# # Attention scores: causal masking moved from TensorE accumulation and fused with the row maximum in one VectorE pass, with the matching semaphores

A Trainium2 kernel in raw Bass, reviewed for correctness before it was run.

## The reference

~~~python
import numpy as np
import jax
import jax.numpy as jnp
def _softmax(x, axis=-1):
    return jax.nn.softmax(x, axis=axis)
def _gelu(x):
    return jax.nn.gelu(x, approximate=True)
def _silu(x):
    return jax.nn.silu(x)
def _sigmoid(x):
    return jax.nn.sigmoid(x)
def _layernorm(x, axis=-1, eps=1e-05):
    m = jnp.mean(x, axis=axis, keepdims=True)
    v = jnp.var(x, axis=axis, keepdims=True)
    return (x - m) / jnp.sqrt(v + eps)
def _scatter_add(tgt, idx, src, axis=0):
    return tgt.at[idx].add(src)
def _segment_sum(src, seg, n):
    return jax.ops.segment_sum(src, seg, n)
kernel_name = 'mk_xattn_ffn_d1_seqx_r4_0b0915'
def setup_inputs(seed: int=0):
    np.random.seed(seed)
    _w = jnp.asarray
    def _rec_inputs():
        import jax
        import jax.numpy as jnp
        _rk = jax.random.key(seed)
        x = -0.0002928 + 1 * jax.random.normal(jax.random.fold_in(_rk, 1), (16, 128, 256), jnp.float32)
        _lenS = 128 - jax.random.randint(jax.random.fold_in(_rk, 7), (16,), 0, max(1, 128 // 4) + 1, jnp.int32)
        _lenS2 = 128 - jax.random.randint(jax.random.fold_in(_rk, 8), (16,), 0, max(1, 128 // 4) + 1, jnp.int32)
        _ctx_1024P = jax.random.normal(jax.random.fold_in(_rk, 11), (16, 16, 256), jnp.float32)
        _ctx_1024c = jax.random.dirichlet(jax.random.fold_in(_rk, 511), 0.3 * jnp.ones((16,), jnp.float32), (16, 128))
        _ctx_1024t = jnp.einsum('bsk,bkd->bsd', _ctx_1024c, _ctx_1024P)
        _ctx_1024t = _ctx_1024t * jax.lax.rsqrt(jnp.mean(jnp.square(_ctx_1024t)) + 1e-12) * 0.953939
        ctx_1024 = -1.39393e-06 + 0.999914 * (_ctx_1024t + 0.3 * jax.random.normal(jax.random.fold_in(_rk, 611), (16, 128, 256), jnp.float32))
        return (x, ctx_1024)
    x, ctx_1024 = _rec_inputs()
    def _L0_xattn_setup():
        import jax, jax.numpy as jnp
        import numpy as np
        N_HEADS = 16
        EMBED = 256
        HEAD_DIM = EMBED // N_HEADS
        key = jax.random.key(seed)
        ks = jax.random.split(key, 11)
        B, S, E = (2, 512, EMBED)
        s = 1.0 / np.sqrt(E)
        return {'q': jax.random.normal(ks[0], (B, S, E), jnp.float32), 'k': jax.random.normal(ks[1], (B, S, E), jnp.float32), 'v': jax.random.normal(ks[2], (B, S, E), jnp.float32), 'Wq': jax.random.normal(ks[3], (E, E), jnp.float32) * s, 'bq': jax.random.normal(ks[4], (E,), jnp.float32) * s, 'Wk': jax.random.normal(ks[5], (E, E), jnp.float32) * s, 'bk': jax.random.normal(ks[6], (E,), jnp.float32) * s, 'Wv': jax.random.normal(ks[7], (E, E), jnp.float32) * s, 'bv': jax.random.normal(ks[8], (E,), jnp.float32) * s, 'Wp': jax.random.normal(ks[9], (E, E), jnp.float32) * s, 'bp': jax.random.normal(ks[10], (E,), jnp.float32) * s}
    _L0_xattn_all = _L0_xattn_setup()
    _L0_xattn_in = {k: v for k, v in _L0_xattn_all.items() if k in ('Wq', 'bq', 'Wk', 'bk', 'Wv', 'bv', 'Wp', 'bp')}
    del _L0_xattn_all
    def _L0_ffn_setup():
        import jax, jax.numpy as jnp
        import numpy as np
        B, S, N_EMBD = (4, 1024, 256)
        HIDDEN = 4 * N_EMBD
        M_BITS_FC = 3
        M_BITS_PROJ = 3
        BLOCK_K = 32
        def block_quant(v, m_bits, bk):
            *lead, K = v.shape
            vb = v.reshape(*lead, K // bk, bk)
            amax = jnp.max(jnp.abs(vb), axis=-1, keepdims=True)
            tiny = jnp.asarray(2.0 ** (-126), v.dtype)
            e = jnp.floor(jnp.log2(jnp.maximum(amax, tiny)))
            scale = jnp.exp2(e - m_bits)
            q = jnp.round(vb / scale) * scale
            q = vb + jax.lax.stop_gradient(q - vb)
            return q.reshape(v.shape)
        def lowprec_linear(x, w, b, m_bits, bk):
            xq = block_quant(x, m_bits, bk)
            wq = block_quant(w, m_bits, bk)
            return jnp.einsum('bsk,nk->bsn', xq, wq) + b
        key = jax.random.key(seed)
        k0, k1, k2 = jax.random.split(key, 3)
        x = jax.random.normal(k0, (B, S, N_EMBD), jnp.float32)
        w_fc = jax.random.normal(k1, (HIDDEN, N_EMBD), jnp.float32) * (1.0 / np.sqrt(N_EMBD))
        b_fc = jnp.zeros((HIDDEN,), jnp.float32)
        w_proj = jax.random.normal(k2, (N_EMBD, HIDDEN), jnp.float32) * (1.0 / np.sqrt(HIDDEN))
        b_proj = jnp.zeros((N_EMBD,), jnp.float32)
        return {'x': x, 'w_fc': w_fc, 'b_fc': b_fc, 'w_proj': w_proj, 'b_proj': b_proj}
    _L0_ffn_all = _L0_ffn_setup()
    _L0_ffn_in = {k: v for k, v in _L0_ffn_all.items() if k in ('w_fc', 'b_fc', 'w_proj', 'b_proj')}
    del _L0_ffn_all
    return {'x': x, 'ctx_1024': ctx_1024, 'L0_xattn_Wq': _L0_xattn_in['Wq'], 'L0_xattn_bq': _L0_xattn_in['bq'], 'L0_xattn_Wk': _L0_xattn_in['Wk'], 'L0_xattn_bk': _L0_xattn_in['bk'], 'L0_xattn_Wv': _L0_xattn_in['Wv'], 'L0_xattn_bv': _L0_xattn_in['bv'], 'L0_xattn_Wp': _L0_xattn_in['Wp'], 'L0_xattn_bp': _L0_xattn_in['bp'], 'L0_ffn_w_fc': _L0_ffn_in['w_fc'], 'L0_ffn_b_fc': _L0_ffn_in['b_fc'], 'L0_ffn_w_proj': _L0_ffn_in['w_proj'], 'L0_ffn_b_proj': _L0_ffn_in['b_proj']}
def reference(x, ctx_1024, L0_xattn_Wq, L0_xattn_bq, L0_xattn_Wk, L0_xattn_bk, L0_xattn_Wv, L0_xattn_bv, L0_xattn_Wp, L0_xattn_bp, L0_ffn_w_fc, L0_ffn_b_fc, L0_ffn_w_proj, L0_ffn_b_proj):
    import jax
    import jax.numpy as jnp
    def _L0_xattn_ref(q, k, v, Wq, bq, Wk, bk, Wv, bv, Wp, bp):
        import jax, jax.numpy as jnp
        import numpy as np
        N_HEADS = 16
        EMBED = 256
        HEAD_DIM = EMBED // N_HEADS
        B, Sq, E = q.shape
        Skv = k.shape[1]
        qh = q @ Wq.T + bq
        kh = k @ Wk.T + bk
        vh = v @ Wv.T + bv
        qh = qh.reshape(B, N_HEADS, Sq, HEAD_DIM)
        kh = kh.reshape(B, N_HEADS, Skv, HEAD_DIM)
        vh = vh.reshape(B, N_HEADS, Skv, HEAD_DIM)
        scale = 1.0 / jnp.sqrt(jnp.float32(HEAD_DIM))
        scores = jnp.einsum('bhqd,bhkd->bhqk', qh, kh) * scale
        causal = jnp.triu(jnp.ones((Sq, Sq), bool), k=1)
        scores = jnp.where(causal, -jnp.inf, scores)
        attn = jax.nn.softmax(scores, axis=-1)
        out = jnp.einsum('bhqk,bhkd->bhqd', attn, vh)
        out = out.reshape(B, Sq, E)
        return out @ Wp.T + bp
    def _L0_ffn_ref(x, w_fc, b_fc, w_proj, b_proj):
        import jax, jax.numpy as jnp
        import numpy as np
        B, S, N_EMBD = (4, 1024, 256)
        HIDDEN = 4 * N_EMBD
        M_BITS_FC = 3
        M_BITS_PROJ = 3
        BLOCK_K = 32
        def block_quant(v, m_bits, bk):
            *lead, K = v.shape
            vb = v.reshape(*lead, K // bk, bk)
            amax = jnp.max(jnp.abs(vb), axis=-1, keepdims=True)
            tiny = jnp.asarray(2.0 ** (-126), v.dtype)
            e = jnp.floor(jnp.log2(jnp.maximum(amax, tiny)))
            scale = jnp.exp2(e - m_bits)
            q = jnp.round(vb / scale) * scale
            q = vb + jax.lax.stop_gradient(q - vb)
            return q.reshape(v.shape)
        def lowprec_linear(x, w, b, m_bits, bk):
            xq = block_quant(x, m_bits, bk)
            wq = block_quant(w, m_bits, bk)
            return jnp.einsum('bsk,nk->bsn', xq, wq) + b
        h = lowprec_linear(x, w_fc, b_fc, M_BITS_FC, BLOCK_K)
        h = jax.nn.gelu(h, approximate=False)
        return lowprec_linear(h, w_proj, b_proj, M_BITS_PROJ, BLOCK_K)
    x = x + _L0_xattn_ref(_layernorm(x, axis=-1), ctx_1024, ctx_1024, L0_xattn_Wq, L0_xattn_bq, L0_xattn_Wk, L0_xattn_bk, L0_xattn_Wv, L0_xattn_bv, L0_xattn_Wp, L0_xattn_bp)
    x = x + _L0_ffn_ref(_layernorm(x, axis=-1), L0_ffn_w_fc, L0_ffn_b_fc, L0_ffn_w_proj, L0_ffn_b_proj)
    return x
_drawn_inputs = setup_inputs
def setup_inputs(seed=0):
    import zlib
    import numpy as np
    out = dict(_drawn_inputs(seed))
    spreads = {'L0_ffn_b_fc': (0.0, 0.1), 'L0_ffn_b_proj': (0.0, 0.1)}
    factors = {}
    for name, (base, spread) in spreads.items():
        noise = np.random.default_rng([zlib.crc32(name.encode()), seed]).standard_normal(out[name].shape)
        drawn = base * np.exp(spread * noise) if base else spread * noise
        out[name] = jnp.asarray(drawn.astype(out[name].dtype))
    for name, factor in factors.items():
        out[name] = (out[name] * factor).astype(out[name].dtype)
    return out
~~~

## The kernel before

This version passed the check below.

Parts that the change does not touch are left out, as marked.

~~~python
from contextlib import ExitStack
import concourse.bass as bass
from concourse import mybir
B, S, E = 16, 128, 256
NH, HD = 16, 16
HID, BLK, MBITS = 1024, 32, 3
P = 128
RPH = S // NH
NJ = E // HD
NPAIR = B // 2
PT = 2 * S
KC = E // P
EPS = 1e-5
BIG = 1e30
SCALE = HD ** -0.5
TINY = 2.0 ** -126
MAGIC = 1.5 * 2.0 ** (23 - MBITS)
NG, NM = 4, 4
NW = 4
def build_program(nc, x, ctx, Wq, bq, Wk, bk, Wv, bv, Wp, bp, w_fc, b_fc, w_proj, b_proj, out):
    f32, bf16, i32 = mybir.dt.float32, mybir.dt.bfloat16, mybir.dt.int32
    ALU, ACT, AX = mybir.AluOpType, mybir.ActivationFunctionType, mybir.AxisListType
    x_v = x.rearrange("b s e -> s b e")
    ctx_v = ctx.rearrange("b s e -> s b e")
    out_v = out.rearrange("b s e -> s b e")
    es = ExitStack()
    with es:
        def sb(name, shape, dt=f32):
            return es.enter_context(nc.sbuf_tensor(name, shape, dt))
        def sem(name):
            return es.enter_context(nc.semaphore(name))
        ident_f = sb("ident_f", [P, P])
        ident_b = sb("ident_b", [P, P], bf16)
        ones_b = sb("ones_b", [65, P], bf16)
        mask_q = sb("mask_q", [P, 2, P], bf16)
        col_i = sb("col_i", [P, P], i32)
        col_f = sb("col_f", [P, P])
        colt_i = sb("colt_i", [P, P], i32)
        colt_f = sb("colt_f", [P, P])
        row_i = sb("row_i", [P, 1], i32)
        row_lo = sb("row_lo", [P, 1], i32)
        row_hi = sb("row_hi", [P, 1], i32)
        row_f = sb("row_f", [P, 1])
        rlo_f = sb("rlo_f", [P, 1])
        rhi_f = sb("rhi_f", [P, 1])
        rowt_f = sb("rowt_f", [P, 1])
        neg_half = sb("neg_half", [P, 2])
        tick = sb("tick", [P, 1])
# ... lines 49 to 52 left out
        BP, BF, BO, BN = 0, E, E + HID, 2 * E + HID
# ... lines 54 to 66 left out
        X = sb("X", [P, B, E])
        XQ = sb("XQ", [P, B, E], bf16)
# ... lines 69 to 77 left out
        QS = [sb(f"QS{n}", [P, NJ // KC * P]) for n in range(2)]
        KS = [sb(f"KS{n}", [P, NJ // KC * P]) for n in range(2)]
        QC = [sb(f"QC{n}", [P, 2 * NM, P]) for n in range(2)]
        VS = [sb(f"VS{n}", [P, NJ // KC * P // 2]) for n in range(2)]
# ... lines 82 to 108 left out
        h_amax = sb("h_amax", [P, HID // BLK])
        h_exp = sb("h_exp", [P, HID // BLK])
        h_mag = [sb(f"h_mag{n}", [P, HID // BLK]) for n in range(2)]
        hqT = [sb(f"hqT{n}", [P, HID // P, P], bf16) for n in range(2)]
        res = [m[:, 0:E] for m in full[0:2]]
        s_banks = es.enter_context(nc.psum_tensor("s_banks", [P, NG, 512], f32))
        bank = [s_banks[:, n, :] for n in range(NG)]
        bank += [es.enter_context(nc.psum_tensor(f"bank{n}", [P, 512], f32)) for n in range(4, 8)]
        t_bank, work0, work1, out_b = bank[4:8]
        down_b, exp_b = bank[6], bank[7]
        names = """x0_in x1_in x_in c0_in c1_in wq_in wk_in wv_in wp_in bias_in brow_in fc_in pj_in
            iota v1_set qs_set warm perm_set row_cast col_cast row_bits wT_in wT_out wp_permuted b_parts b_moved ones_set
            bn1 ag1 eps1 pow1 xn_ready tx_done tx_copied tc_done tc_copied
            proj_done proj_copied q_stacked k_stacked v_stacked q_apart bias_scaled
            s_done max_done exp_done pt_done pt_copied av_done v_done v_copied
            o_copied o_moved lden_done rden_done newton onrm_done y_done y_copied
            bn2 ag2 eps2 pow2 xn2_done amax2 exp2 mag2 round2 xq_done
            w_amax_done w_exp_done w_mag_done w_round fc_ready wtr_done wtr_copied
            tq_done tq_copied f1_done gelu_done h_amax_done h_exp_done h_mag_done h_round hq_done
            th_done th_copied f2_done f2_copied res_done stored0 stored1""".split()
        sm = {n: sem(n) for n in names}
        def quant_exp(eng, dst, src):
            return eng.tensor_scalar(dst.bitcast(i32), src.bitcast(i32), 0x7F800000, None, ALU.bitwise_and)
        def quant_mag(eng, dst, src):
            return eng.tensor_scalar(dst, src, TINY, MAGIC, ALU.max, ALU.mult)
        LAST_OUT = 5
        def hid_b(par):
            return s_banks[:, 2 * par:2 * par + 2, :]
        def apart():
            nc.vector.memset(tick[:, :], 0.0)
# ... lines 139 to 168 left out
        def _(sp):
# ... lines 170 to 173 left out
            with nc.allow_non_contiguous_dma(reason="biases, one element per partition"):
                for t, bb in enumerate((bk, bq, bv)):
                    for c in range(KC):
                        sp.dma_start(bias[:, t, c:c + 1],
                                     bb.rearrange("(j c d o) -> c d j o", c=KC, d=HD, o=1)[c]).then_inc(sm["bias_in"], 16)
            sp.dma_start(wp_rows[:, :, :], Wp.rearrange("(a p) e -> p a e", p=P)).then_inc(sm["wp_in"], 16)
            for bb, at, w in ((bp, BP, E), (b_fc, BF, HID), (b_proj, BO, E)):
                sp.dma_start(b_rows[at // P:(at + w) // P, :], bb.rearrange("(r n) -> r n", n=P)).then_inc(sm["brow_in"], 16)
            def stack_rows(p, par, t):
                to, arrived = ((KS, sm["k_stacked"]), (QS, sm["q_stacked"]))[t]
                sp.wait_ge(sm["proj_copied"], 3 * p + t + 1)
                for g in range(NG):
                    if p or t == 0 or g == NG - 1:
                        sp.dma_start(to[par][32 * g:32 * g + HD, :], full[t][:, g * P:(g + 1) * P])\
                          .then_inc(arrived, 16)
            def stack_values(p, par):
                sp.wait_ge(sm["proj_copied"], 3 * p + 3)
                for n in range(2 * NG):
                    sp.dma_start(VS[par][HD * n:HD * n + HD, :], full[2][:, n * 64:(n + 1) * 64])\
                      .then_inc(sm["v_stacked"], 16)
            def load_ctx(p, par):
                sp.wait_ge(sm["tc_done"], p + 1)
                sp.dma_start(cbuf[par][:, :, :], ctx_v[:, bass.ds(2 * p + 4, 2), :]).then_inc(sm[f"c{par}_in"], 16)
            stack_rows(0, 0, 0)
            sp.wait_ge(sm["qs_set"], 2)
            stack_rows(0, 0, 1)
            stack_values(0, 0)
            load_ctx(0, 0)
            load_ctx(1, 1)
            sp.wait_ge(sm["ones_set"], 3)
            sp.wait_ge(sm["b_parts"], 4)
            for n in range(3):
                sp.dma_start(bpart[32 * n:32 * n + 1, :], b_part[n][:, :]).then_inc(sm["b_moved"], 16)
            sp.dma_start(fc_rows[:, :, :], w_fc.rearrange("(a p) e -> p a e", p=P)).then_inc(sm["fc_in"], 16)
            sp.dma_start(pj_rows[:, :, :], w_proj.rearrange("(a p) e -> p a e", p=P)).then_inc(sm["pj_in"], 16)
            def move_out(p):
                sp.wait_ge(sm["o_copied"], 2 * p + 2)
                if p:
                    sp.wait_ge(sm["onrm_done"], p)
                for g in range(NG):
                    for n in range(2):
                        lo = 32 * g + HD * n
                        sp.dma_start(oden[n][:, g, :, :, :].rearrange("p c b x -> p (c b x)"),
                                     oT[lo:lo + HD, :, :, :, :].rearrange("p j b k r -> p (j b k r)"))\
                          .then_inc(sm["o_moved"], 16)
            def step(i, par, first, last):
                if not last:
                    if not first:
                        sp.wait_ge(sm["s_done"], NW * i)
                    stack_rows(i + 1, 1 - par, 0)
                if not first:
                    move_out(i - 1)
                if not last:
                    if not first:
                        sp.wait_ge(sm["q_apart"], i)
                    stack_rows(i + 1, 1 - par, 1)
                    if not first:
                        sp.wait_ge(sm["v_done"], i)
                    stack_values(i + 1, 1 - par)
                if i < NPAIR - 4:
# ... lines 234 to 237 left out
            def tile(t, par, first, last):
                sp.wait_ge(sm["res_done"], t + 1)
                sp.dma_start(out_v[:, bass.ds(t, 1), :], res[par]).then_inc(sm[f"stored{par}"], 16)
            tiles(sp, tile)
            for par in range(2):
                sp.wait_ge(sm[f"stored{par}"], 8 * B)
        @block.scalar
        def _(act):
# ... lines 246 to 248 left out
            act.dma_start(cbuf[1][:, :, :], ctx_v[:, 2:4, :]).then_inc(sm["c1_in"], 16)
            def copy_proj(p, t):
                act.wait_ge(sm["proj_done"], 3 * p + t + 1)
                if type(p) is not int or p:
                    stacked, n_dma = ((sm["k_stacked"], NG), (sm["q_stacked"], NG), (sm["v_stacked"], 2 * NG))[t]
                    act.wait_ge(stacked, 16 * n_dma * p)
                for c in range(KC):
                    src = proj_bank(p, t)[:, c * PT:(c + 1) * PT]
                    if t < 2:
                        ins = nc.scalar.activation(
                            full[t][:, :].rearrange("p (g n c r) -> p c g n r", g=NG, n=2 * NM, c=KC)[:, c],
                            src.rearrange("p (g n r) -> p g n r", g=NG, n=2 * NM), ACT.Identity,
                            bias=(bias_q[:, c:c + 1] if t else bias[:, t, c:c + 1]), scale=(SCALE if t else 1.0))
                    else:
                        for b in range(2):
                            ins = nc.scalar.activation(
                                full[t][:, :].rearrange("p (g b c r m) -> p b c g r m", g=NG, b=2, c=KC,
                                                        r=RPH)[:, b, c],
                                src.rearrange("p (g b m r) -> p b g r m", g=NG, r=RPH, b=2)[:, b],
                                ACT.Identity, bias=bias[:, t, c:c + 1])
                ins.then_inc(sm["proj_copied"], 1)
            def copy_tx(p):
                act.wait_ge(sm["tx_done"], p + 1)
                if p:
                    act.wait_ge(sm["proj_done"], 3 * p - 1)
                nc.scalar.copy(xnT[:, :, :].rearrange("p k t -> p (k t)"), x_bank(p)[:, :]).then_inc(sm["tx_copied"], 1)
            def copy_tc(p):
                act.wait_ge(sm["tc_done"], p + 1)
                if p:
                    act.wait_ge(sm["proj_done"], 3 * p)
                nc.scalar.copy(cT[:, :, :].rearrange("p k t -> p (k t)"), c_bank(p)[:, :]).then_inc(sm["tc_copied"], 1)
            def copy_v(i, par):
                act.wait_ge(sm["v_done"], i + 1)
                if i > 1:
                    act.wait_ge(sm["av_done"], NW * (i - 1))
                nc.scalar.copy(V1[par][:, :, :, :, 0:HD].rearrange("p m g b d -> p (m g b) d"),
                              work1[:, :].rearrange("p (h d) -> p h d", d=HD)).then_inc(sm["v_copied"], 1)
# ... lines 286 to 295 left out
            act.wait_ge(sm["bias_in"], 16 * 6)
            copy_proj(0, 0)
            copy_wT(2)
            act.wait_ge(sm["bias_scaled"], 1)
            copy_proj(0, 1)
            act.wait_ge(sm["proj_copied"], 2)
            act.wait_ge(sm["qs_set"], 1)
            for g in range(NG - 1):
                act.dma_start(QS[0][32 * g:32 * g + HD, :], full[1][:, g * P:(g + 1) * P]).then_inc(sm["q_stacked"], 16)
            copy_proj(0, 2)
            copy_tc(1)
            def exps(k):
                act.wait_ge(sm["max_done"], k + 1)
                if k >= 4:
                    act.wait_ge(sm["pt_done"], k - 3)
                for u in range(2):
                    for s in range(2):
                        ins = nc.scalar.activation(prob[:, k % 4, u, s, :],
                                                   s_banks[:, 2 * (k % 2) + u, s * P:(s + 1) * P],
                                                   ACT.Exp, bias=negm[:, k % 4, u, s:s + 1])
                ins.then_inc(sm["exp_done"], 1)
            def invert(p):
                act.wait_ge(sm["o_moved"], 128 * p + 128)
                if p:
                    act.wait_ge(sm["onrm_done"], p)
                nc.scalar.activation(lden[:, :], oden[1][:, :, :, :, :].rearrange("p g c b t -> p (g c b t)"),
                                     ACT.Ln).then_inc(sm["lden_done"], 1)
                act.wait_ge(sm["lden_done"], p + 1)
                nc.scalar.activation(rden[:, :], lden[:, :], ACT.Exp, scale=-1.0).then_inc(sm["rden_done"], 1)
            def copy_tq(t, par):
                act.wait_ge(sm["tq_done"], t + 1)
                if t == 0:
# ... lines 328 to 337 left out
            def copy_out(i, b):
                act.wait_ge(sm["av_done"], NW * i + 2 * b + 2)
                if b == 0:
                    act.wait_ge(sm["o_moved"], 128 * i)
# ... lines 342 to 414 left out
        def _(pool):
            nc.gpsimd.iota(col_i[:, :], pattern=[[1, P]], base=0, channel_multiplier=0).then_inc(sm["iota"], 1)
            nc.gpsimd.iota(colt_i[:, :], pattern=[[1, NJ], [NJ, RPH]], base=0, channel_multiplier=0).then_inc(sm["iota"], 1)
            nc.gpsimd.iota(row_i[:, :], pattern=[[0, 1]], base=0, channel_multiplier=1).then_inc(sm["iota"], 1)
            nc.gpsimd.memset(neg_half[:, :], -0.5).then_inc(sm["ones_set"], 1)
            nc.gpsimd.memset(ones_b[:, :], 1.0).then_inc(sm["ones_set"], 1)
            def power1(p):
                pool.wait_ge(sm["eps1"], p + 1)
                nc.gpsimd.tensor_tensor(rs1[:, :], ve1[:, :], neg_half[:, :], ALU.pow).then_inc(sm["pow1"], 1)
            def power2(p):
                pool.wait_ge(sm["eps2"], p + 1)
                nc.gpsimd.tensor_tensor(rs2[:, :], ve2[:, :], neg_half[:, :], ALU.pow).then_inc(sm["pow2"], 1)
            def round_rows(p):
                pool.wait_ge(sm["round2"], p + 1)
                nc.gpsimd.tensor_tensor(XQ[:, bass.ds(2 * p, 2), :].rearrange("p b (k c) -> p (b k) c", c=BLK),
                                        blocks(xr2[:, :, :].rearrange("p b e -> p (b e)")),
                                        spread(x_mag[:, :], 2 * E // BLK), ALU.subtract).then_inc(sm["xq_done"], 1)
            pool.wait_ge(sm["ones_set"], 1)
            power1(0)
            pool.wait_ge(sm["xn_ready"], 2)
            for n in range(2):
                nc.gpsimd.memset(QS[n][:, :], 0.0).then_inc(sm["qs_set"], 1)
            nc.gpsimd.memset(bpart[:, :], 0.0).then_inc(sm["ones_set"], 1)
            for n in range(2):
                nc.gpsimd.memset(V1[n][:, :, :, :, HD:2 * HD], 1.0).then_inc(sm["v1_set"], 1)
            power1(1)
            def queries_apart(p, par):
                pool.wait_ge(sm["q_stacked"], 16 * NG * (p + 1))
                if p > 1:
                    pool.wait_ge(sm["s_done"], NW * (p - 1))
                nc.gpsimd.tensor_copy(QC[par][:, :, :].rearrange("p n (j w) -> p n j w", j=NJ // KC),
                                      QS[par][:, :].rearrange("p (j n w) -> p n j w", j=NJ // KC, n=2 * NM))\
                    .then_inc(sm["q_apart"], 1)
            by_group = [m.rearrange("p (g n t) -> p g n t", g=NG, n=2 * KC)
                        for m in (oden[0][:, :, :, :, :].rearrange("p g c b t -> p (g c b t)"),
                                  oden[1][:, :, :, :, :].rearrange("p g c b t -> p (g c b t)"), rden[:, :])]
            def by_token(ap):
                return ap.rearrange("p (n g t) -> p g n t", g=NG, n=2 * KC)
            def normalise(p):
                pool.wait_ge(sm["rden_done"], p + 1)
# ... lines 455 to 464 left out
                nc.gpsimd.tensor_tensor(onrm[:, :, :, :].rearrange("p c b t -> p (c b t)"), off2[:, :],
                                        nout[:, :], ALU.mult).then_inc(sm["onrm_done"], 1)
            def step(i, par, first, last):
                if i > 1:
# ... lines 469 to 486 left out
            def round_weights(u):
# ... lines 488 to 493 left out
                pool.wait_ge(sm["w_mag_done"], u + 1)
                nc.gpsimd.tensor_tensor(flat, flat, mag, ALU.add).then_inc(sm["w_round"], 1)
                pool.wait_ge(sm["w_round"], u + 1)
                nc.gpsimd.tensor_tensor(blocks(dst[:, :, :].rearrange("p a e -> p (a e)")[:, some]), flat, mag,
# ... lines 498 to 518 left out
            def add_res(t, par):
                pool.wait_ge(sm["f2_copied"], t + 1)
                nc.gpsimd.tensor_tensor(res[par], res[par], X[:, bass.ds(t, 1), :].rearrange("p o e -> p (o e)"),
                                        ALU.add).then_inc(sm["res_done"], 1)
            tiles(pool, tile)
            add_res(B - 2, 0)
            add_res(B - 1, 1)
        @block.vector
        def _(dve):
            V = nc.vector
            dve.wait_ge(sm["iota"], 3)
            V.tensor_copy(col_f[:, :], col_i[:, :]).then_inc(sm["col_cast"], 1)
            V.tensor_copy(colt_f[:, :], colt_i[:, :]).then_inc(sm["col_cast"], 1)
            V.tensor_copy(row_f[:, :], row_i[:, :]).then_inc(sm["row_cast"], 1)
            V.tensor_scalar(row_lo[:, :], row_i[:, :], RPH - 1, 4, ALU.bitwise_and,
                            ALU.logical_shift_left).then_inc(sm["row_bits"], 1)
            V.tensor_scalar(row_hi[:, :], row_i[:, :], 3, None, ALU.logical_shift_right).then_inc(sm["row_bits"], 1)
            dve.wait_ge(sm["row_bits"], 2)
            V.tensor_copy(rlo_f[:, :], row_lo[:, :]).then_inc(sm["row_cast"], 1)
            V.tensor_copy(rhi_f[:, :], row_hi[:, :]).then_inc(sm["row_cast"], 1)
            dve.wait_ge(sm["row_cast"], 3)
            V.tensor_tensor(rowt_f[:, :], rlo_f[:, :], rhi_f[:, :], ALU.add).then_inc(sm["row_cast"], 1)
            dve.wait_ge(sm["col_cast"], 2)
            V.tensor_scalar(ident_f[:, :], col_f[:, :], row_f[:, :], None, ALU.is_equal).then_inc(sm["perm_set"], 1)
            def stats1(p):
                if type(p) is int and p == 0:
# ... lines 545 to 549 left out
                for b in range(2):
                    V.bn_stats(st1[:, b, :], X[:, bass.ds(2 * p + b, 1), :].rearrange("p o e -> p (o e)"))\
                        .then_inc(sm["bn1"], 1)
                dve.wait_ge(sm["bn1"], 2 * p + 2)
                apart()
                for b in range(2):
                    V.bn_aggr(mv1[:, b, :], st1[:, b, :]).then_inc(sm["ag1"], 1)
                dve.wait_ge(sm["ag1"], 2 * p + 2)
                V.tensor_scalar(ve1[:, :], mv1[:, :, 1], EPS, None, ALU.add).then_inc(sm["eps1"], 1)
            def norm1(p):
                dve.wait_ge(sm["pow1"], p + 1)
                if type(p) is not int or p:
                    dve.wait_ge(sm["tx_done"], p)
                for b in range(2):
                    V.tensor_scalar(xn[:, b, :], X[:, bass.ds(2 * p + b, 1), :].rearrange("p o e -> p (o e)"),
                                    mv1[:, b, 0:1], rs1[:, b:b + 1], ALU.subtract, ALU.mult)\
                        .then_inc(sm["xn_ready"], 1)
            stats1(0)
            norm1(0)
            V.tensor_scalar(ident_b[:, :], col_f[:, :], row_f[:, :], None, ALU.is_equal).then_inc(sm["ones_set"], 1)
            dve.wait_ge(sm["row_cast"], 4)
            for g in range(2):
                V.tensor_scalar(mask_q[:, g, :], colt_f[:, :], rowt_f[:, :], -BIG, ALU.is_gt, ALU.mult)\
                    .then_inc(sm["ones_set"], 1)
            dve.wait_ge(sm["bias_in"], 16 * 6)
            V.tensor_scalar(bias_q[:, :], bias[:, 1, :], SCALE, None, ALU.mult).then_inc(sm["bias_scaled"], 1)
            stats1(1)
            norm1(1)
            dve.wait_ge(sm["brow_in"], 48)
            V.tensor_copy(b_part[0][:, :], b_rows[:, :]).then_inc(sm["b_parts"], 1)
            dve.wait_ge(sm["b_parts"], 1)
            V.tensor_tensor(b_rest[:, :], b_rows[:, :], b_part[0][:, :], ALU.subtract).then_inc(sm["b_parts"], 1)
            V.tensor_tensor(b_part[1][:, :], b_rows[:, :], b_part[0][:, :], ALU.subtract).then_inc(sm["b_parts"], 1)
            dve.wait_ge(sm["b_parts"], 3)
            V.tensor_tensor(b_part[2][:, :], b_rest[:, :], b_part[1][:, :], ALU.subtract).then_inc(sm["b_parts"], 1)
            dve.wait_ge(sm["wp_in"], 16)
            for a in range(KC):
                V.tensor_copy(wp_perm[:, a, :, :].rearrange("p c (d j) -> p c d j", d=HD),
                              wp_rows[:, a, :].rearrange("p (j c d) -> p c d j", c=KC, d=HD))\
                    .then_inc(sm["wp_permuted"], 1)
            dve.wait_ge(sm["wT_in"], 4)
            V.tensor_copy(wpT[:, :, :].rearrange("p c f -> p (c f)"), bank[3][:, :]).then_inc(sm["wT_out"], 1)
            dve.wait_ge(sm["q_stacked"], 16 * NG)
            V.tensor_copy(QC[0][:, :, :].rearrange("p n (j w) -> p n j w", j=NJ // KC),
                          QS[0][:, :].rearrange("p (j n w) -> p n j w", j=NJ // KC, n=2 * NM)).then_inc(sm["q_apart"], 1)
            def maxes(k):
                dve.wait_ge(sm["s_done"], k // 2 + 1)
                V.tensor_reduce(negm[:, k % 4, :, :],
                                s_banks[:, 2 * (k % 2):2 * (k % 2) + 2, 0:2 * P].rearrange("p u (s t) -> p u s t", s=2),
                                axis=AX.X, op=ALU.max, negate=True).then_inc(sm["max_done"], 1)
            def copy_pt(k):
                dve.wait_ge(sm["pt_done"], k + 1)
                if k >= 4:
                    dve.wait_ge(sm["av_done"], k // 2 - 1)
                V.tensor_copy(probT[:, k % 4, :, :, :].rearrange("p u s t -> p (u s t)"), pt_bank(k)[:, :])\
                    .then_inc(sm["pt_copied"], 1)
            by_group = [m.rearrange("p (g n t) -> p g n t", g=NG, n=2 * KC)
                        for m in (oden[0][:, :, :, :, :].rearrange("p g c b t -> p (g c b t)"),
                                  oden[1][:, :, :, :, :].rearrange("p g c b t -> p (g c b t)"), rden[:, :])]
            def by_token(ap):
                return ap.rearrange("p (n g t) -> p g n t", g=NG, n=2 * KC)
            def normalise_last():
                dve.wait_ge(sm["o_moved"], 128 * NPAIR)
# ... lines 613 to 616 left out
                V.tensor_tensor(by_token(onrm[:, :, :, :].rearrange("p c b t -> p (c b t)")), by_group[0],
                                by_group[2], ALU.mult).then_inc(sm["onrm_done"], 1)
            def residual(p):
                dve.wait_ge(sm["y_done"], p + 1)
                xp = X[:, bass.ds(2 * p, 2), :].rearrange("p b e -> p (b e)")
                V.tensor_tensor(xp, y_bank(p)[:, :], xp, ALU.add).then_inc(sm["y_copied"], 1)
            def stats2(p):
                dve.wait_ge(sm["y_copied"], p + 1)
# ... lines 625 to 632 left out
                dve.wait_ge(sm["ag2"], 2 * p + 2)
                V.tensor_scalar(ve2[:, :], mv2[:, :, 1], EPS, None, ALU.add).then_inc(sm["eps2"], 1)
            def quantise(p):
                dve.wait_ge(sm["pow2"], p + 1)
# ... lines 637 to 642 left out
                V.tensor_reduce(x_amax[:, :], blocks(flat), axis=AX.X, op=ALU.max,
                                apply_absolute_value=True).then_inc(sm["amax2"], 1)
            def quantise_rest(p):
                flat = xn2[:, :, :].rearrange("p b e -> p (b e)")
# ... lines 647 to 653 left out
                V.tensor_tensor(blocks(xr2[:, :, :].rearrange("p b e -> p (b e)")), blocks(flat),
                                spread(x_mag[:, :], 2 * E // BLK), ALU.add).then_inc(sm["round2"], 1)
            def weight_part(u):
                n, q = divmod(u, 4)
# ... lines 658 to 660 left out
            def weight_exponents(u):
                n, flat, mag, nb = weight_part(u)
                dve.wait_ge(sm[("fc_in", "pj_in")[n]], 16)
                V.tensor_reduce(w_amax[:, :], blocks(flat), axis=AX.X, op=ALU.max,
                                apply_absolute_value=True).then_inc(sm["w_amax_done"], 1)
                dve.wait_ge(sm["w_amax_done"], u + 1)
                quant_exp(V, w_exp[:, :], w_amax[:, :]).then_inc(sm["w_exp_done"], 1)
                dve.wait_ge(sm["w_exp_done"], u + 1)
                quant_mag(V, mag, w_exp[:, :]).then_inc(sm["w_mag_done"], 1)
            EXPONENTS_AT = {(0, 3): 0, (1, 0): 1, (1, 1): 2, (1, 3): 3, (2, 1): 4, (2, 3): 5, (3, 3): 6, (4, 3): 7}
# ... lines 671 to 717 left out
            def tile(t, par, first, last):
# ... lines 719 to 725 left out
                V.tensor_reduce(h_amax[:, :].rearrange("p (n k) -> p n k", n=2),
                                hid_b(par).rearrange("p n (k b) -> p n k b", b=BLK), axis=AX.X, op=ALU.max,
                                apply_absolute_value=True).then_inc(sm["h_amax_done"], 1)
                dve.wait_ge(sm["h_amax_done"], t + 1)
                exps = h_exp[:, :] if t < 2 or t == LAST_OUT else exp_b[:, 0:HID // BLK]
# ... lines 731 to 749 left out
        def _(pe):
            T = nc.tensor
            def by_rows(to, k, b):
                return to[:, k * PT:(k + 1) * PT].rearrange("p (g b w) -> p g b w", g=NG, b=2)[:, :, b]
            def trans_x(p):
                pe.wait_ge(sm["xn_ready"], 2 * p + 2)
                if p:
                    pe.wait_ge(sm["tc_copied"], p + 1)
                for b in range(2):
                    for k in range(KC):
                        ins = T.transpose(by_rows(x_bank(p), k, b), xn[:, b, P * k:P * k + P], ident_f[:, :])
                ins.then_inc(sm["tx_done"], 1)
            def trans_c(p, par):
                pe.wait_ge(sm[f"c{par}_in"], 8 * (p - par) + 16)
# ... lines 764 to 767 left out
                for b in range(2):
                    for k in range(KC):
                        ins = T.transpose(by_rows(c_bank(p), k, b), cbuf[par][:, b, P * k:P * k + P], ident_f[:, :])
                ins.then_inc(sm["tc_done"], 1)
            def project(p, t):
                if t < 2:
                    pe.wait_ge(sm[("tc_copied", "tx_copied")[t]], p + 1)
                if p:
                    pe.wait_ge(sm["proj_copied"], 3 * p + t)
# ... lines 777 to 784 left out
            def trans_w(n):
# ... lines 786 to 790 left out
                ins.then_inc(sm["wT_in"], 1)
            pe.wait_ge(sm["ones_set"], 2)
            for n in range(40):
                ins = T.matmul(bank[3][:, 0:P], ones_b[:, :], ones_b[:, :], start=True, stop=True)
# ... lines 795 to 806 left out
            pe.wait_ge(sm["wp_permuted"], 2)
            for c in range(KC):
                for a in range(KC):
                    ins = T.transpose(bank[3][:, (KC * c + a) * P:(KC * c + a + 1) * P],
                                      wp_perm[:, a, c, :], ident_f[:, :])
            ins.then_inc(sm["wT_in"], 1)
            trans_c(1, 1)
            def scores(i, w, par):
                if w == 0:
                    pe.wait_ge(sm["k_stacked"], 16 * NG * (i + 1))
                    pe.wait_ge(sm["q_apart"], i + 1)
                if w or i:
                    pe.wait_ge(sm["exp_done"], 2 * (NW * i + w))
                for g in range(NG):
                    T.matmul(s_banks[:, g, 0:2 * P], ident_b[:, :], mask_q[:, :, :].rearrange("p s t -> p (s t)"),
                             start=True, stop=False)
                for s in range(2):
                    n = 2 * w + s
                    for g in range(NG):
                        rows = slice(32 * g, 32 * g + HD)
                        ins = T.matmul(s_banks[:, g, s * P:(s + 1) * P], QC[par][rows, n, :],
                                       KS[par][rows, :].rearrange("p (j n w) -> p n j w", j=NJ // KC,
                                                                  n=2 * NM)[:, n],
                                       start=False, stop=(s == 1))
                ins.then_inc(sm["s_done"], 1)
            def transpose_probs(k):
                pe.wait_ge(sm["exp_done"], k + 1)
                if k:
                    pe.wait_ge(sm["pt_copied"], k if pt_bank(k) is t_bank else k - 1)
                for u in range(2):
                    for s in range(2):
                        ins = T.transpose(pt_bank(k)[:, (2 * u + s) * P:(2 * u + s + 1) * P],
                                          prob[:, k % 4, u, s, :], ident_f[:, :])
                ins.then_inc(sm["pt_done"], 1)
            def values(i, par):
                pe.wait_ge(sm["v_stacked"], 16 * 2 * NG * (i + 1))
                if i < NPAIR - 1:
                    pe.wait_ge(sm["tx_copied"], i + 2)
                else:
                    pe.wait_ge(sm["wtr_copied"], 2)
# ... lines 847 to 849 left out
            def attend(i, w):
                pe.wait_ge(sm["pt_copied"], 2 * (NW * i + w) + 2)
                if w == 0:
                    pe.wait_ge(sm["v_copied"], i + 1)
# ... lines 854 to 861 left out
            def project_out(p):
# ... lines 863 to 866 left out
                    pe.wait_ge(sm["v_copied"], NPAIR)
                elif p == NPAIR - 2:
                    pe.wait_ge(sm["y_copied"], p)
                else:
                    pe.wait_ge(sm["o_copied"], 2 * NPAIR)
                for b in range(2):
                    o = y_bank(p)[:, b * E:(b + 1) * E]
                    T.matmul(o, ones_b[:, :], bpart[:, BP:BP + E], start=True, stop=False)
                    for c in range(KC):
                        ins = T.matmul(o, onrm[:, c, b, :], wpT[:, c, :], start=False, stop=(c == KC - 1))
                ins.then_inc(sm["y_done"], 1)
            pe.wait_ge(sm["wT_out"], 4)
            pe.wait_ge(sm["ones_set"], 6)
            pe.wait_ge(sm["v1_set"], 2)
            def trans_q(t):
                if t < 2:
                    pe.wait_ge(sm["xq_done"], 1)
                    pe.wait_ge(sm["wtr_copied"], 4)
                elif t == 2:
                    pe.wait_ge(sm["xq_done"], 4)
                    pe.wait_ge(sm["pt_copied"], 2 * NW * NPAIR)
                else:
                    pe.wait_ge(sm["tq_copied"], t)
                    if t == 8:
                        pe.wait_ge(sm["xq_done"], 5)
# ... lines 892 to 945 left out
            def trans_weights(n):
# ... lines 947 to 954 left out
                for a in range(8):
                    if n < 2:
                        src = fc_q[:, a, P * n:P * n + P]
                    else:
                        m, f = divmod(8 * (n - 2) + a, KC)
                        src = pj_q[:, f, P * m:P * m + P]
                    ins = T.transpose(dst[:, a, :], src, ident_b[:, :])
                ins.then_inc(sm["wtr_done"], 1)
            steps(pe, step)
            def ffn_up(t, par):
                pe.wait_ge(sm["tq_copied"], t + 1)
                if t < 2:
                    pe.wait_ge(sm["exp_done"], 2 * NW * NPAIR - 1 + t)
                for n in range(2):
                    if t >= 2:
                        pe.wait_ge(sm["h_round"], 2 * t - 3 + n)
                    o = bank[2 * par + n][:, :]
                    T.matmul(o, ones_b[:, :], bpart[:, BF + 512 * n:BF + 512 * n + 512], start=True, stop=False)
                    for k in range(KC):
                        ins = T.matmul(o, xqT[par][:, k, :], wfcT[:, k, 512 * n:512 * n + 512],
                                       start=False, stop=(k == KC - 1))
                    ins.then_inc(sm["f1_done"], 1)
            transpose_probs(2 * NW * NPAIR - 2)
            ffn_up(0, 0)
            attend(NPAIR - 1, 2)
            transpose_probs(2 * NW * NPAIR - 1)
            ffn_up(1, 1)
            attend(NPAIR - 1, 3)
# ... lines 983 to 1020 left out
_INS = ['x', 'ctx_1024', 'L0_xattn_Wq', 'L0_xattn_bq', 'L0_xattn_Wk', 'L0_xattn_bk', 'L0_xattn_Wv', 'L0_xattn_bv',
        'L0_xattn_Wp', 'L0_xattn_bp', 'L0_ffn_w_fc', 'L0_ffn_b_fc', 'L0_ffn_w_proj', 'L0_ffn_b_proj']
def kernel(**inputs):
# ... lines 1024 to 1029 left out
    for name in _INS:
        a = np.ascontiguousarray(inputs[name])
        arrays[f"in_{name}"] = a
        args.append(nc.dram_tensor(f"in_{name}", a.shape, mb.dt.from_np(a.dtype), kind="ExternalInput").ap())
    args.append(nc.dram_tensor("out_0", (B, S, E), mb.dt.float32, kind="ExternalOutput").ap())
# ... lines 1035 to 1038 left out
~~~

## The change

The causal mask is no longer added by four extra matmuls per window. Queries are projected with a negated scale, so PSUM receives minus the scores. One VectorE `tensor_tensor_reduce` per 128×128 block adds a positive fp32 mask, writes the result to `prob` in SBUF and takes the row minimum into `negm`. ScalarE then runs Exp in place on `prob` with scale -1. The score banks are therefore free once VectorE has read them, and TensorE can start the next window without waiting for the exponentials.

~~~diff
--- before.py
+++ after.py
@@ -11,8 +11,9 @@
 PT = 2 * S
 KC = E // P
 EPS = 1e-5
 BIG = 1e30
+LARGEST = 3e38
 SCALE = HD ** -0.5
 TINY = 2.0 ** -126
 MAGIC = 1.5 * 2.0 ** (23 - MBITS)
 NG, NM = 4, 4
@@ -31,9 +32,9 @@
             return es.enter_context(nc.semaphore(name))
         ident_f = sb("ident_f", [P, P])
         ident_b = sb("ident_b", [P, P], bf16)
         ones_b = sb("ones_b", [65, P], bf16)
-        mask_q = sb("mask_q", [P, 2, P], bf16)
+        mask_f = sb("mask_f", [P, P])
         col_i = sb("col_i", [P, P], i32)
         col_f = sb("col_f", [P, P])
         colt_i = sb("colt_i", [P, P], i32)
         colt_f = sb("colt_f", [P, P])
@@ -117,9 +118,9 @@
         t_bank, work0, work1, out_b = bank[4:8]
         down_b, exp_b = bank[6], bank[7]
         names = """x0_in x1_in x_in c0_in c1_in wq_in wk_in wv_in wp_in bias_in brow_in fc_in pj_in
             iota v1_set qs_set warm perm_set row_cast col_cast row_bits wT_in wT_out wp_permuted b_parts b_moved ones_set
-            bn1 ag1 eps1 pow1 xn_ready tx_done tx_copied tc_done tc_copied
+            bpart_set bn1 ag1 eps1 pow1 xn_ready tx_done tx_copied tc_done tc_copied
             proj_done proj_copied q_stacked k_stacked v_stacked q_apart bias_scaled
             s_done max_done exp_done pt_done pt_copied av_done v_done v_copied
             o_copied o_moved lden_done rden_done newton onrm_done y_done y_copied
             bn2 ag2 eps2 pow2 xn2_done amax2 exp2 mag2 round2 xq_done
@@ -199,9 +200,9 @@
             stack_rows(0, 0, 1)
             stack_values(0, 0)
             load_ctx(0, 0)
             load_ctx(1, 1)
-            sp.wait_ge(sm["ones_set"], 3)
+            sp.wait_ge(sm["bpart_set"], 1)
             sp.wait_ge(sm["b_parts"], 4)
             for n in range(3):
                 sp.dma_start(bpart[32 * n:32 * n + 1, :], b_part[n][:, :]).then_inc(sm["b_moved"], 16)
             sp.dma_start(fc_rows[:, :, :], w_fc.rearrange("(a p) e -> p a e", p=P)).then_inc(sm["fc_in"], 16)
@@ -257,9 +258,9 @@
                     if t < 2:
                         ins = nc.scalar.activation(
                             full[t][:, :].rearrange("p (g n c r) -> p c g n r", g=NG, n=2 * NM, c=KC)[:, c],
                             src.rearrange("p (g n r) -> p g n r", g=NG, n=2 * NM), ACT.Identity,
-                            bias=(bias_q[:, c:c + 1] if t else bias[:, t, c:c + 1]), scale=(SCALE if t else 1.0))
+                            bias=(bias_q[:, c:c + 1] if t else bias[:, t, c:c + 1]), scale=(-SCALE if t else 1.0))
                     else:
                         for b in range(2):
                             ins = nc.scalar.activation(
                                 full[t][:, :].rearrange("p (g b c r m) -> p b c g r m", g=NG, b=2, c=KC,
@@ -304,16 +305,13 @@
                 act.dma_start(QS[0][32 * g:32 * g + HD, :], full[1][:, g * P:(g + 1) * P]).then_inc(sm["q_stacked"], 16)
             copy_proj(0, 2)
             copy_tc(1)
             def exps(k):
-                act.wait_ge(sm["max_done"], k + 1)
-                if k >= 4:
-                    act.wait_ge(sm["pt_done"], k - 3)
                 for u in range(2):
                     for s in range(2):
-                        ins = nc.scalar.activation(prob[:, k % 4, u, s, :],
-                                                   s_banks[:, 2 * (k % 2) + u, s * P:(s + 1) * P],
-                                                   ACT.Exp, bias=negm[:, k % 4, u, s:s + 1])
+                        act.wait_ge(sm["max_done"], 4 * k + 2 * u + s + 1)
+                        ins = nc.scalar.activation(prob[:, k % 4, u, s, :], prob[:, k % 4, u, s, :], ACT.Exp,
+                                                   bias=negm[:, k % 4, u, s:s + 1], scale=-1.0)
                 ins.then_inc(sm["exp_done"], 1)
             def invert(p):
                 act.wait_ge(sm["o_moved"], 128 * p + 128)
                 if p:
@@ -433,9 +431,9 @@
             power1(0)
             pool.wait_ge(sm["xn_ready"], 2)
             for n in range(2):
                 nc.gpsimd.memset(QS[n][:, :], 0.0).then_inc(sm["qs_set"], 1)
-            nc.gpsimd.memset(bpart[:, :], 0.0).then_inc(sm["ones_set"], 1)
+            nc.gpsimd.memset(bpart[:, :], 0.0).then_inc(sm["bpart_set"], 1)
             for n in range(2):
                 nc.gpsimd.memset(V1[n][:, :, :, :, HD:2 * HD], 1.0).then_inc(sm["v1_set"], 1)
             power1(1)
             def queries_apart(p, par):
@@ -567,13 +565,12 @@
             stats1(0)
             norm1(0)
             V.tensor_scalar(ident_b[:, :], col_f[:, :], row_f[:, :], None, ALU.is_equal).then_inc(sm["ones_set"], 1)
             dve.wait_ge(sm["row_cast"], 4)
-            for g in range(2):
-                V.tensor_scalar(mask_q[:, g, :], colt_f[:, :], rowt_f[:, :], -BIG, ALU.is_gt, ALU.mult)\
-                    .then_inc(sm["ones_set"], 1)
+            V.tensor_scalar(mask_f[:, :], colt_f[:, :], rowt_f[:, :], BIG, ALU.is_gt, ALU.mult)\
+                .then_inc(sm["ones_set"], 1)
             dve.wait_ge(sm["bias_in"], 16 * 6)
-            V.tensor_scalar(bias_q[:, :], bias[:, 1, :], SCALE, None, ALU.mult).then_inc(sm["bias_scaled"], 1)
+            V.tensor_scalar(bias_q[:, :], bias[:, 1, :], -SCALE, None, ALU.mult).then_inc(sm["bias_scaled"], 1)
             stats1(1)
             norm1(1)
             dve.wait_ge(sm["brow_in"], 48)
             V.tensor_copy(b_part[0][:, :], b_rows[:, :]).then_inc(sm["b_parts"], 1)
@@ -593,11 +590,16 @@
             V.tensor_copy(QC[0][:, :, :].rearrange("p n (j w) -> p n j w", j=NJ // KC),
                           QS[0][:, :].rearrange("p (j n w) -> p n j w", j=NJ // KC, n=2 * NM)).then_inc(sm["q_apart"], 1)
             def maxes(k):
                 dve.wait_ge(sm["s_done"], k // 2 + 1)
-                V.tensor_reduce(negm[:, k % 4, :, :],
-                                s_banks[:, 2 * (k % 2):2 * (k % 2) + 2, 0:2 * P].rearrange("p u (s t) -> p u s t", s=2),
-                                axis=AX.X, op=ALU.max, negate=True).then_inc(sm["max_done"], 1)
+                if k >= 4:
+                    dve.wait_ge(sm["pt_done"], k - 3)
+                for u in range(2):
+                    for s in range(2):
+                        V.tensor_tensor_reduce(prob[:, k % 4, u, s, :],
+                                               s_banks[:, 2 * (k % 2) + u, s * P:(s + 1) * P], mask_f[:, :],
+                                               1.0, LARGEST, ALU.add, ALU.min, negm[:, k % 4, u, s:s + 1])\
+                            .then_inc(sm["max_done"], 1)
             def copy_pt(k):
                 dve.wait_ge(sm["pt_done"], k + 1)
                 if k >= 4:
                     dve.wait_ge(sm["av_done"], k // 2 - 1)
@@ -815,20 +817,17 @@
                 if w == 0:
                     pe.wait_ge(sm["k_stacked"], 16 * NG * (i + 1))
                     pe.wait_ge(sm["q_apart"], i + 1)
                 if w or i:
-                    pe.wait_ge(sm["exp_done"], 2 * (NW * i + w))
-                for g in range(NG):
-                    T.matmul(s_banks[:, g, 0:2 * P], ident_b[:, :], mask_q[:, :, :].rearrange("p s t -> p (s t)"),
-                             start=True, stop=False)
+                    pe.wait_ge(sm["max_done"], 8 * (NW * i + w))
                 for s in range(2):
                     n = 2 * w + s
                     for g in range(NG):
                         rows = slice(32 * g, 32 * g + HD)
                         ins = T.matmul(s_banks[:, g, s * P:(s + 1) * P], QC[par][rows, n, :],
                                        KS[par][rows, :].rearrange("p (j n w) -> p n j w", j=NJ // KC,
                                                                   n=2 * NM)[:, n],
-                                       start=False, stop=(s == 1))
+                                       start=True, stop=True)
                 ins.then_inc(sm["s_done"], 1)
             def transpose_probs(k):
                 pe.wait_ge(sm["exp_done"], k + 1)
                 if k:
@@ -875,9 +874,9 @@
                     for c in range(KC):
                         ins = T.matmul(o, onrm[:, c, b, :], wpT[:, c, :], start=False, stop=(c == KC - 1))
                 ins.then_inc(sm["y_done"], 1)
             pe.wait_ge(sm["wT_out"], 4)
-            pe.wait_ge(sm["ones_set"], 6)
+            pe.wait_ge(sm["ones_set"], 4)
             pe.wait_ge(sm["v1_set"], 2)
             def trans_q(t):
                 if t < 2:
                     pe.wait_ge(sm["xq_done"], 1)
@@ -963,9 +962,9 @@
             steps(pe, step)
             def ffn_up(t, par):
                 pe.wait_ge(sm["tq_copied"], t + 1)
                 if t < 2:
-                    pe.wait_ge(sm["exp_done"], 2 * NW * NPAIR - 1 + t)
+                    pe.wait_ge(sm["max_done"], 4 * (2 * NW * NPAIR - 1 + t))
                 for n in range(2):
                     if t >= 2:
                         pe.wait_ge(sm["h_round"], 2 * t - 3 + n)
                     o = bank[2 * par + n][:, :]
~~~

## The check

The check is the build for the chip, then a run in the instruction-level simulator with its race detector on. The run must end, and the outputs must be finite and agree with the reference within bounds. The ways it can end:

A. it passes
B. a data race: two accesses to the same memory (SBUF, PSUM or DRAM) that nothing orders, a PSUM bank conflict among them
C. a semaphore race: a wait that different increments can meet, or an increment or clear that is not ordered with a wait and can change what the wait sees
D. deadlock or hang: instructions wait on each other for ever, whether the build finds the cycle, the simulator stops, or the run times out
E. NaN or inf turns up in an output or on the way
F. wrong values: finite, but they differ from the reference by more than the check allows
G. a read of memory that was never written or still holds another tile's data, or an access out of bounds
H. the build refuses the kernel: no space, an operand or instruction that the hardware rules do not allow, or a check of the builder such as low-precision accumulation
I. the chip stops the program with an error

## The review, before the run

**Algebra.** Queries use `scale=(-SCALE if t else 1.0)`, and `bias_q` is scaled by `-SCALE`, so weight and bias terms flip together. `prob` holds -s, or 1e30 where masked. `negm` is min(-s), which is -max(s). Exp of `-1.0*prob + negm` is exp(s - max), and masked entries give exp(-1e30) = 0. The diagonal is never masked, so each minimum is finite. `LARGEST` 3e38 fits fp32 and exceeds BIG. Nothing visible uses the projected queries except the scores.

**PSUM score banks.** TensorE writes bank g, and only VectorE reads it now. `maxes(k)` makes four increments and a window has two k, so eight per window. `pe.wait_ge(sm["max_done"], 8 * (NW * i + w))` therefore covers every read of all earlier windows.
- `ffn_up(0)` waits for 4·63 = 252, which is through k = 62, the last user of banks 0 and 1.
- `ffn_up(1)` waits for 256, the total, and takes banks 2 and 3.
- `scores(0, 0)` has no such wait, but the removed mask matmuls already wrote all four banks there. Its ordering against setup is unchanged.

**Written bits.** Each product now uses `start=True, stop=True`. The s=1 matmul clears bits over the s=0 columns but not their data, as the Trainium skill's PSUM page describes. Nothing accumulates there afterwards. The four row groups go to four different banks.

**`prob` and `negm`, four slots each.** VectorE is now the first writer. `dve.wait_ge(sm["pt_done"], k - 3)` means transpose k-4 has finished reading `prob`. That transpose waited on `exp_done`, so exps(k-4) has finished with `negm` too. ScalarE lost its own `pt_done` wait but inherits the order through `max_done`. Its per-block wait `4 * k + 2 * u + s + 1` matches the emission order of a single in-order producer. The transpose against `ident_f` implies `prob` is fp32.

**Deadlock.** The new `pt_done` wait on VectorE is the main suspicion, because the step bodies are not shown.
- The tail begins with transpose 62 after all scores, with attend(7, 2) between it and transpose 63. This suggests that window W holds transposes 2W-2 and 2W-1.
- Then transposes 2W-4 and 2W-3, which maxes(2W) and maxes(2W+1) need, precede scores(W) on TensorE. The `s_done` wait already implies them.
- Transpose 2W-3 needs copy_pt(2W-4). The old kernel would have hung unless VectorE issued that copy before maxes(2W).

No new cycle appears. The TensorE wait became looser, from `exp_done` to `max_done`.

**Setup counts.** `ones_set` now gets neg_half, ones_b, ident_b and mask_f, which is 4 and matches the TensorE wait.
- The early wait for 2 is unambiguous: ident_b follows `norm1(0)`, which follows `pow1`, issued by GpSimd after both of its memsets.
- `bpart_set` has one increment and one wait. SP waits for it before the `b_moved` DMAs. TensorE must still wait for those DMAs in code not shown, so the bpart memset stays ordered through them.

**`mask_f` read by its own engine.** VectorE has no direct wait on its write. Its first reader waits on `s_done`, and TensorE issues scores only after `ones_set` reaches 4, so completion is ordered through TensorE.

**Operands.** Each instruction has one PSUM input, one SBUF input, a `[P, 128]` fp32 output and a `[P, 1]` accumulator, all starting at partition 0. `mask_f` is 512 bytes per partition, the same as the old `mask_q`.

**Least trust.** The call `V.tensor_tensor_reduce(..., 1.0, LARGEST, ALU.add, ALU.min, ...)` deserves the least. It depends on the argument order, on `min` being accepted as the accumulating operation, and on the scalar being the reduction's initial value. Second is any hidden bank reuse that relied on the old `exp_done` wait in `scores`. `transpose_probs` still waits on `exp_done` soon afterwards, which limits the exposure.

Chances: A 0.82, B 0.05, C 0.01, D 0.03, E 0.01, F 0.03, G 0.01, H 0.04, I 0.00.

Forecast: A.

## The result

The version passed the check.

## An earlier try

An earlier version of this change deadlocked:

~~~text
DeadlockException: Deadlock detected!
simulate(): machine quiescent with 32 timeline(s) still parked — deadlock:
  core 0 I-1383: parked on SemWait { wait: SyncWait { sync_type: semaphore, id: 129, ant_name: Some("eps1"), wait_mode: sem_ge_imm, wait_value: Some(3), wait_reg: None }, receive_overhead_ns: 35 }
  core 0 I-1385: parked on DeviceAcquire { device: Engine { engine: Pool, component: WAIT_STAGE }, role: OTHER, parts: DeviceParts { mask: 65535, mode: 0 } }
  core 0 I-1387: parked on DeviceAcquire { device: Engine { engine: Pool, component: WAIT_STAGE }, role: OTHER, parts: DeviceParts { mask: 65535, mode: 0 } }
  core 0 I-1389: parked on DeviceAcquire { device: Engine { engine: Pool, component: WAIT_STAGE }, role: OTHER, parts: DeviceParts { mask: 65535, mode: 0 } }
  core 0 I-1391: parked on DeviceAcquire { device: Engine { engine: Pool, component: WAIT_STAGE }, role: OTHER, parts: DeviceParts { mask: 65535, mode: 0 } }
  core 0 I-1393: parked on DeviceAcquire { device: Engine { engine: Pool, component: WAIT_STAGE }, role: OTHER, parts: DeviceParts { mask: 65535, mode: 0 } }
[cut]
~~~

From that version to this one:

~~~diff
--- before.py
+++ after.py
@@ -113,19 +113,19 @@
         hqT = [sb(f"hqT{n}", [P, HID // P, P], bf16) for n in range(2)]
         res = [m[:, 0:E] for m in full[0:2]]
         s_banks = es.enter_context(nc.psum_tensor("s_banks", [P, NG, 512], f32))
         bank = [s_banks[:, n, :] for n in range(NG)]
         bank += [es.enter_context(nc.psum_tensor(f"bank{n}", [P, 512], f32)) for n in range(4, 8)]
         t_bank, work0, work1, out_b = bank[4:8]
         down_b, exp_b = bank[6], bank[7]
         names = """x0_in x1_in x_in c0_in c1_in wq_in wk_in wv_in wp_in bias_in brow_in fc_in pj_in
             iota v1_set qs_set warm perm_set row_cast col_cast row_bits wT_in wT_out wp_permuted b_parts b_moved ones_set
-            bn1 ag1 eps1 pow1 xn_ready tx_done tx_copied tc_done tc_copied
+            bpart_set bn1 ag1 eps1 pow1 xn_ready tx_done tx_copied tc_done tc_copied
             proj_done proj_copied q_stacked k_stacked v_stacked q_apart bias_scaled
             s_done max_done exp_done pt_done pt_copied av_done v_done v_copied
             o_copied o_moved lden_done rden_done newton onrm_done y_done y_copied
             bn2 ag2 eps2 pow2 xn2_done amax2 exp2 mag2 round2 xq_done
             w_amax_done w_exp_done w_mag_done w_round fc_ready wtr_done wtr_copied
             tq_done tq_copied f1_done gelu_done h_amax_done h_exp_done h_mag_done h_round hq_done
             th_done th_copied f2_done f2_copied res_done stored0 stored1""".split()
         sm = {n: sem(n) for n in names}
         def quant_exp(eng, dst, src):
@@ -195,19 +195,19 @@
             def load_ctx(p, par):
                 sp.wait_ge(sm["tc_done"], p + 1)
                 sp.dma_start(cbuf[par][:, :, :], ctx_v[:, bass.ds(2 * p + 4, 2), :]).then_inc(sm[f"c{par}_in"], 16)
             stack_rows(0, 0, 0)
             sp.wait_ge(sm["qs_set"], 2)
             stack_rows(0, 0, 1)
             stack_values(0, 0)
             load_ctx(0, 0)
             load_ctx(1, 1)
-            sp.wait_ge(sm["ones_set"], 3)
+            sp.wait_ge(sm["bpart_set"], 1)
             sp.wait_ge(sm["b_parts"], 4)
             for n in range(3):
                 sp.dma_start(bpart[32 * n:32 * n + 1, :], b_part[n][:, :]).then_inc(sm["b_moved"], 16)
             sp.dma_start(fc_rows[:, :, :], w_fc.rearrange("(a p) e -> p a e", p=P)).then_inc(sm["fc_in"], 16)
             sp.dma_start(pj_rows[:, :, :], w_proj.rearrange("(a p) e -> p a e", p=P)).then_inc(sm["pj_in"], 16)
             def move_out(p):
                 sp.wait_ge(sm["o_copied"], 2 * p + 2)
                 if p:
                     sp.wait_ge(sm["onrm_done"], p)
@@ -426,19 +426,19 @@
                 pool.wait_ge(sm["round2"], p + 1)
                 nc.gpsimd.tensor_tensor(XQ[:, bass.ds(2 * p, 2), :].rearrange("p b (k c) -> p (b k) c", c=BLK),
                                         blocks(xr2[:, :, :].rearrange("p b e -> p (b e)")),
                                         spread(x_mag[:, :], 2 * E // BLK), ALU.subtract).then_inc(sm["xq_done"], 1)
             pool.wait_ge(sm["ones_set"], 1)
             power1(0)
             pool.wait_ge(sm["xn_ready"], 2)
             for n in range(2):
                 nc.gpsimd.memset(QS[n][:, :], 0.0).then_inc(sm["qs_set"], 1)
-            nc.gpsimd.memset(bpart[:, :], 0.0).then_inc(sm["ones_set"], 1)
+            nc.gpsimd.memset(bpart[:, :], 0.0).then_inc(sm["bpart_set"], 1)
             for n in range(2):
                 nc.gpsimd.memset(V1[n][:, :, :, :, HD:2 * HD], 1.0).then_inc(sm["v1_set"], 1)
             power1(1)
             def queries_apart(p, par):
                 pool.wait_ge(sm["q_stacked"], 16 * NG * (p + 1))
                 if p > 1:
                     pool.wait_ge(sm["s_done"], NW * (p - 1))
                 nc.gpsimd.tensor_copy(QC[par][:, :, :].rearrange("p n (j w) -> p n j w", j=NJ // KC),
                                       QS[par][:, :].rearrange("p (j n w) -> p n j w", j=NJ // KC, n=2 * NM))\
@@ -869,19 +869,19 @@
                 else:
                     pe.wait_ge(sm["o_copied"], 2 * NPAIR)
                 for b in range(2):
                     o = y_bank(p)[:, b * E:(b + 1) * E]
                     T.matmul(o, ones_b[:, :], bpart[:, BP:BP + E], start=True, stop=False)
                     for c in range(KC):
                         ins = T.matmul(o, onrm[:, c, b, :], wpT[:, c, :], start=False, stop=(c == KC - 1))
                 ins.then_inc(sm["y_done"], 1)
             pe.wait_ge(sm["wT_out"], 4)
-            pe.wait_ge(sm["ones_set"], 6)
+            pe.wait_ge(sm["ones_set"], 4)
             pe.wait_ge(sm["v1_set"], 2)
             def trans_q(t):
                 if t < 2:
                     pe.wait_ge(sm["xq_done"], 1)
                     pe.wait_ge(sm["wtr_copied"], 4)
                 elif t == 2:
                     pe.wait_ge(sm["xq_done"], 4)
                     pe.wait_ge(sm["pt_copied"], 2 * NW * NPAIR)
                 else:
~~~

## Which parts matter

Each of these was run through the same check:

- the change without its part at lines 830 to 967 (from `start=False, stop=(s == 1))`) of the kernel before: deadlocked ("DeadlockException: Deadlock detected! / simulate(): machine quiescent with 32 timeline(s) still parked — deadlock: /   core 0 I-1383: parked on SemWait { wait: SyncWait { sync_type: semaphore, id: 130, ant_name: Some("eps1"), wait_mode: sem_ge_imm, wait_value: Some(3), wait_reg: None }, receive_overhead_ns: 35 }")

## Why

The version passed, so nothing the check looks for went wrong on this run. These are the places where a small slip could have shown.

**The count on `ones_set`.** The kernel before made six increments: `neg_half`, `ones_b`, `ident_b`, two for `mask_q` and one for `bpart`. TensorE waited for 6. The change makes one mask in place of two.

In the earlier try `bpart` still incremented `ones_set`, so five increments stood against `pe.wait_ge(sm["ones_set"], 6)`. That wait stands before `steps(pe, step)`. No printed instruction makes a sixth increment, so this is a wait that nothing can meet, not a cycle.

The run with the part at lines 830 to 967 left out restores the 6. There `bpart` already has its own `bpart_set`, so only four increments exist. It deadlocked in the same way.

The first parked line printed is GpSimd's wait for `eps1` at 3. In code order `stats1(0)` and `stats1(1)` supply two before the steps, and `power1(2)` is the first call that needs a third. That third increment comes from VectorE's next `stats1`, presumably inside the steps. The printed lines do not include TensorE's parked wait, and the step bodies are left out, so the chain between the two is an inference. The id of `eps1` is 129 in one run and 130 in the other, as one name added before it would give.

This version counts four against `pe.wait_ge(sm["ones_set"], 4)`, and one against `sp.wait_ge(sm["bpart_set"], 1)`.

**Reuse of the score banks.** Only VectorE reads the scores from them now. `maxes(k)` makes four increments and a window has two values of k, so `pe.wait_ge(sm["max_done"], 8 * (NW * i + w))` covers every earlier read of scores. Keeping the old factor 2 with the new semaphore could have let TensorE overwrite unread scores (not run). `ffn_up` waits for 252 and 256, which are the last reads of banks 0 and 1 and then of banks 2 and 3.

**Start flags.** The mask matmul used to open each bank's group. With it gone, `start=True, stop=True` makes each product overwrite. By that page's rule for the chip, products with `start=False` kept would meet written bits left by earlier matmuls and add to what the banks still hold. The left-out run restored `start=False` too, but it also restored the count of 6, which alone explains its deadlock. It therefore says nothing about the flags or about the `ffn_up` wait.

**`prob` and `negm`.** VectorE writes them first, after `dve.wait_ge(sm["pt_done"], k - 3)`. Transpose k-4 itself waited for `exp_done`, so the slot's earlier Exp has also ended. ScalarE waits block by block with `4 * k + 2 * u + s + 1`, which matches the order of emission. Left on ScalarE alone, the `pt_done` wait would come after VectorE's write and would not by itself protect the slot; the order would then rest on other waits, such as the `s_done` wait that the review says already implies it (not run).

**Signs.** `-SCALE` appears in both the activation scale and `bias_q`, the mask is `BIG`, the reduction is `ALU.min`, and Exp has `scale=-1.0`. Missing one of them would change the softmax (not run). Agreement with the reference supports this reading of the `tensor_tensor_reduce` arguments.

**What is not settled.** No run isolates the sign change, the bank waits or the `pt_done` wait. Nothing shown measures time, so the intended overlap is untested.

## On a chip

The Trainium skill's page "PSUM — Partial Sum Buffer" says that two engines on one bank and quadrant at once raise an error, so the new `max_done` ordering must hold under the chip's real timing. That page allows a VectorE instruction at most one PSUM tensor input, which the new `tensor_tensor_reduce` respects. Nothing shown runs this `tensor_tensor_reduce` form on a chip or times the kernel there.

## The review in hindsight

The review was right. The step that the other runs bear out is "`ones_set` now gets neg_half, ones_b, ident_b and mask_f, which is 4 and matches the TensorE wait". That is the count the earlier try and the left-out run got wrong. Its counts for `max_done`, 8 per window and 252 and 256 for `ffn_up`, also follow from the code.

One statement is too firm. "Transpose 2W-3 needs copy_pt(2W-4)" holds only where `pt_bank(k) is t_bank`; otherwise the line asks for `k - 1`, which is one copy fewer. Which bank that transpose uses is not shown. The argument that VectorE's `pt_done` wait closes no cycle thus rested partly on an inferred order, though the review said "suggests" there. The pass shows that no deadlock occurred.

The place named as least trusted, the arguments of `tensor_tensor_reduce`, was a fair choice from the code and caused no failure in the check. The title's area had its demonstrated failures in the setup semaphore instead, which the review had checked and closed.

## What to carry to other kernels

When a change removes or merges an instruction that increments a shared setup semaphore, recount every increment against every wait on it: here five or four increments against a wait for 6 went with a deadlock whose first parked line names another semaphore. When an accumulating group loses its opening matmul, check the start flag of the matmul that now comes first, since the Trainium skill's page "PSUM — Partial Sum Buffer" says that a matmul without it adds wherever the written bit is set. A run that deadlocks in setup gives no evidence about reverted edits that would execute only after the blocked wait.
